# A change to a kernel

A Trainium2 kernel in raw Bass. Each change is traced through the code before it is run; then its result is given, and at the end why.

## The inputs

From the reference program:

~~~python
kernel_name = 'mk_macaron_d1_jaxref_r8_043eac'
_drawn_inputs = setup_inputs
def setup_inputs(seed: int=0):
    np.random.seed(seed)
    _w = jnp.asarray
    def _L0_attn_setup():
        import jax, jax.numpy as jnp
        import numpy as np
        from jax import lax
        N_EMBD = 128
        N_HEAD = 16
        HEAD_DIM = N_EMBD // N_HEAD
        EPS = 1e-06
        B, T = (4, 256)
        def _feature_map(x):
            return jax.nn.elu(x) + 1.0
        key = jax.random.key(seed)
        ks = jax.random.split(key, 5)
        scale = 1.0 / np.sqrt(N_EMBD)
        return {'x': jax.random.normal(ks[0], (B, T, N_EMBD), jnp.float32), 'W_attn': jax.random.normal(ks[1], (N_EMBD, 3 * N_EMBD), jnp.float32) * scale, 'b_attn': jax.random.normal(ks[2], (3 * N_EMBD,), jnp.float32) * 0.01, 'W_proj': jax.random.normal(ks[3], (N_EMBD, N_EMBD), jnp.float32) * scale, 'b_proj': jax.random.normal(ks[4], (N_EMBD,), jnp.float32) * 0.01}
    _L0_attn_in = _L0_attn_setup()
    def _L0_ffn_setup():
        import jax, jax.numpy as jnp
        import numpy as np
        B, S = (4, 64)
        H = 128
        I = 352
        E = 8
        K = 2
        IS = 176
        key = jax.random.key(seed)
        ks = jax.random.split(key, 8)
        def init(k, shape, fan_in):
            return (jax.random.normal(k, shape, jnp.float32) / np.sqrt(fan_in)).astype(jnp.float32)
        return {'hidden_states': jax.random.normal(ks[0], (B, S, H), jnp.float32), 'gate_w': init(ks[1], (H, E), H), 'Wg': init(ks[2], (E, H, I), H), 'Wu': init(ks[3], (E, H, I), H), 'Wd': init(ks[4], (E, I, H), I), 'Sg': init(ks[5], (H, IS), H), 'Su': init(ks[6], (H, IS), H), 'Sd': init(ks[7], (IS, H), IS)}
    _L0_ffn_in = _L0_ffn_setup()
    _d = {'L0_attn_x': _L0_attn_in['x'], 'L0_attn_W_attn': _L0_attn_in['W_attn'], 'L0_attn_b_attn': _L0_attn_in['b_attn'], 'L0_attn_W_proj': _L0_attn_in['W_proj'], 'L0_attn_b_proj': _L0_attn_in['b_proj'], 'L0_ffn_gate_w': _L0_ffn_in['gate_w'], 'L0_ffn_Wg': _L0_ffn_in['Wg'], 'L0_ffn_Wu': _L0_ffn_in['Wu'], 'L0_ffn_Wd': _L0_ffn_in['Wd'], 'L0_ffn_Sg': _L0_ffn_in['Sg'], 'L0_ffn_Su': _L0_ffn_in['Su'], 'L0_ffn_Sd': _L0_ffn_in['Sd']}
    _x0 = _d['L0_attn_x']
    _d['L0_attn_x'] = jax.random.normal(jax.random.fold_in(jax.random.key(seed), 1), (32, 256, 128), dtype=_x0.dtype)
    del _x0
    return _d
def setup_inputs(seed=0):
    import zlib
    import numpy as np
    out = dict(_drawn_inputs(seed))
    spreads = {}
    factors = {'L0_attn_b_attn': 3.526, 'L0_attn_b_proj': 3.795}
    for name, (base, spread) in spreads.items():
        noise = np.random.default_rng([zlib.crc32(name.encode()), seed]).standard_normal(out[name].shape)
        drawn = base * np.exp(spread * noise) if base else spread * noise
        out[name] = jnp.asarray(drawn.astype(out[name].dtype))
    for name, factor in factors.items():
        out[name] = (out[name] * factor).astype(out[name].dtype)
    return out
~~~

## The kernel

This version passes the check below. Parts that the changes do not touch are left out, as marked.

~~~python
# ... lines 1 to 3 stand in the diff
F32, F16, I32, U32 = mybir.dt.float32, mybir.dt.float16, mybir.dt.int32, mybir.dt.uint32
ALU = mybir.AluOpType
ACT = mybir.ActivationFunctionType
AX = mybir.AxisListType
P = 128
D = 128
E = 8
K = 2
FI = 352
# ... lines 13 to 16 left out
NJ = 4
GT = NJ * TILE
NG = T // GT
HEADS, HD = 16, 8
BLK = 256
HALVES = BLK // P
NBLK = T * K // BLK + E
NC = 3
FP = NC * P
SC = 2
UNITS = SC * 2
SW = FS // SC
REGION = T + BLK
ROWS = E * REGION + E * BLK
# ... lines 31 to 36 stand in the diff
PHASES = 5
LAST = 4
def macaron(nc, x, w_attn, b_attn, w_proj, b_proj, gate_w, wg, wu, wd, sg, su, sd, out):
    ctx = ExitStack()
    with ctx:
        def sb(name, shape, dt=F32):
            return ctx.enter_context(nc.sbuf_tensor(name, shape, dt))
        def ps(name, shape, dt=F32):
            return ctx.enter_context(nc.psum_tensor(name, shape, dt))
        def sem(name):
            return ctx.enter_context(nc.semaphore(name))
# ... lines 48 to 50 left out
        PR = sb("PR", [P, NG * NJ * K])
        WG = sb("WG", [P, 2, E * FP], F16)
        WU = sb("WU", [P, 2, E * FP], F16)
        WD = sb("WD", [P, 2, E * NC * D], F16)
        GW = sb("GW", [P, 2, E], F16)
        SGW = sb("SGW", [P, 2, FS], F16)
        SUW = sb("SUW", [P, 2, FS], F16)
        SDW = sb("SDW", [P, 2, SC * D], F16)
        AW = sb("AW", [P, 2, 3 * D], F16)
        PW = sb("PW", [P, 2, D], F16)
# ... lines 61 to 64 left out
        def reused(pattern, **sizes):
            n, at = 1, taken[0]
            for size in sizes.values():
                n *= size
            taken[0] += n
            return space[:, at:at + n].rearrange(pattern, **sizes)
        small_w = sb("small_w", [P, 2 * FS + SC * D + 4 * D + E])
        bias_f = sb("bias_f", [P, 4 * D])
        bias_l = sb("bias_l", [P, 4 * D], F16)
        bias = sb("bias", [P, 4 * D], F16)
# ... lines 75 to 80 stand in the diff
        ones32 = sb("ones32", [P, P])
        expert_no = sb("expert_no", [P, NJ, E])
        block_no = sb("block_no", [P, NBLK])
        base = sb("base", [P, E])
        base_i = sb("base_i", [P, E], I32)
        region0 = sb("region0", [P, E])
        pad_rows = sb("pad_rows", [P, HALVES, WORDS])
# ... lines 88 to 95 left out
        xT = [sb(f"xT{u}", [P, 2, GT], F16) for u in range(2)]
        lg = sb("lg", [P, NJ, E])
        top = sb("top", [P, NJ, E])
        which = sb("which", [P, NJ, E], U32)
        margin = sb("margin", [P, NJ])
        pick = sb("pick", [P, K, NJ, E])
        chosen = sb("chosen", [P, NJ, E], F16)
# ... lines 103 to 110 left out
        shT = sb("shT", [SW, 2, SC, GT], F16)
# ... lines 112 to 121 left out
        eT = [sb(f"eT{u}", [P, 2, BLK], F16) for u in range(2)]
        esil = [sb(f"esil{u}", [P, NC * BLK]) for u in range(2)]
        eh32 = [sb(f"eh32{u}", [P, NC * BLK]) for u in range(2)]
        ehT = [sb(f"ehT{u}", [P, 2, NC, BLK], F16) for u in range(2)]
        ey = [sb(f"ey{u}", [P, HALVES, D]) for u in range(2)]
        second = sb("second", [P, 2, HALVES])
        places = sb("places", [P, NBLK * HALVES])
        eidx = [sb(f"eidx{u}", [P, HALVES], U32) for u in range(2)]
        carrier = sb("carrier", [P, 2])
        Y = [reused("p (k j d) -> p k j d", k=K, j=NJ, d=D) for u in range(2)]
# ... lines 132 to 138 stand in the diff
        kv = reused("p (q a w) -> p q a w", q=2, a=2, w=KVW)
        prod = sb("prod", [P, 2, KVW])
# ... lines 141 to 147 stand in the diff
        PSUM = ps("PSUM", [P, 8 * 512])
        def bank(n, m=1):
            return PSUM[:, 512 * n:512 * (n + m)]
# ... lines 151 to 156 stand in the diff
        PE_T = bank(7).bitcast(F16)
        PE_Y = bank(6)
        s_small_weights, s_first_tokens, s_tokens = sem("s_small_weights"), sem("s_first_tokens"), sem("s_tokens")
        s_filled, s_constants, s_weights_low, s_weights_high = sem("s_filled"), sem("s_constants"), sem("s_weights_low"), sem("s_weights_high")
        s_expert_weights, s_bias_zeroed = [sem(f"s_expert_weights{w}") for w in range(3)], sem("s_bias_zeroed")
        s_phase = sem("s_phase")
        s_norm_high, s_norm_low, s_norm_turned, s_xT = sem("s_norm_high"), sem("s_norm_low"), sem("s_norm_turned"), sem("s_xT")
        s_logits, s_chosen, s_positions, s_placed_rows = sem("s_logits"), sem("s_chosen"), sem("s_positions"), sem("s_placed_rows")
        s_margin, s_tanh = sem("s_margin"), sem("s_tanh")
        s_shared_products, s_shared_silu, s_shared_hidden, s_shared_high, s_shared_low, s_shared_out, s_shared_added = (
            sem("s_shared_products"), sem("s_shared_silu"), sem("s_shared_hidden"), sem("s_shared_high"), sem("s_shared_low"), sem("s_shared_out"), sem("s_shared_added"))
        s_scattered = [sem("s_scattered0"), sem("s_scattered1")]
        s_row_ends, s_padded = sem("s_row_ends"), sem("s_padded")
        s_block_rows = [sem("s_block_rows0"), sem("s_block_rows1")]
        s_block_turned, s_block_T, s_block_products, s_block_silu, s_block_hidden, s_block_high, s_block_low, s_block_out, s_block_results, s_block_places = (
            sem("s_block_turned"), sem("s_block_T"), sem("s_block_products"), sem("s_block_silu"), sem("s_block_hidden"), sem("s_block_high"), sem("s_block_low"),
            sem("s_block_out"), sem("s_block_results"), sem("s_block_places"))
        s_carrier = sem("s_carrier")
        s_results = [sem("s_results0"), sem("s_results1")]
        s_Y = [sem("s_Y0"), sem("s_Y1")]
        s_YL = [sem(f"s_YL{u}") for u in range(LAST)]
        s_combined, s_weighed, s_deviations = sem("s_combined"), sem("s_weighed"), sem("s_deviations")
# ... lines 179 to 186 stand in the diff
                eng.wait_ge(s, v)
        def phase_end(eng, n):
            eng.drain().then_inc(s_phase, 1)
            eng.wait_ge(s_phase, PHASES * n)
        def pairs(eng, first, last, step, tail=2):
            step(first, 0)
            step(first + 1, 1)
            with eng.Fori(0, (last - first - 2 - tail) // 2) as i:
                step(i * 2 + (first + 2), 0)
                step(i * 2 + (first + 3), 1)
            for n in range(last - tail, last):
# ... lines 198 to 217 left out
        def _(sp):
# ... lines 219 to 243 left out
            def pads(f):
                wait(sp, s_row_ends, f + 1)
# ... lines 246 to 252 left out
            def load_block(f):
                def step(n, u):
                    m = n - f * NBLK
                    wait(sp, s_block_T, n - 1)
                    wait(sp, s_block_places, n - 1)
# ... lines 258 to 263 left out
            def load_results(g, u):
                wait(sp, s_combined, g - 1)
# ... lines 266 to 293 left out
        @block.gpsimd
        def _(pool):
            pool.memset(bias_f[:, :], 0.0)
            pool.drain().then_inc(s_bias_zeroed, 1)
            pool.memset(ones16[:, :], 1.0)
            pool.memset(rows_a[:, :], 0.0)
# ... lines 300 to 313 stand in the diff
            pool.affine_select(out=upto[:, :], in_=ones32[:, :], compare_op=ALU.is_ge, fill=0.0, base=0,
                               pattern=[[1, P]], channel_multiplier=-1)
            pool.affine_select(out=is_row[:, :], in_=is_row[:, :], compare_op=ALU.not_equal, fill=1.0, base=0,
                               pattern=[[-1, 2]], channel_multiplier=1)
            pool.iota(expert_no[:, :, :], [[0, NJ], [1, E]], base=0, channel_multiplier=0,
                      allow_small_or_imprecise_dtypes=True)
            pool.iota(block_no[:, :], [[1, NBLK]], base=0, channel_multiplier=0,
                      allow_small_or_imprecise_dtypes=True)
            pool.iota(region0[:, :], [[REGION, E]], base=0, channel_multiplier=0,
                      allow_small_or_imprecise_dtypes=True)
            for u in range(2):
                pool.iota(row[u][:, :, WORDS - 2], [[TILE, NJ]], base=u * GT, channel_multiplier=1,
                          allow_small_or_imprecise_dtypes=True)
            pool.drain().then_inc(s_constants, 1)
            def scatter(n, u):
                pool.wait_ge(s_placed_rows, n + 1)
                pool.tensor_tensor(dstc[:, :, :], dstf[u][:, :, :],
                                   ones32[:, 0:K * NJ].rearrange("p (k j) -> p k j", k=K), ALU.mult)
# ... lines 332 to 338 left out
            def results(n, u):
                pool.wait_ge(s_block_results, n + 1)
                pool.tensor_tensor(carrier[:, u:u + 1], ones32[:, 0:1], ones32[:, 0:1], ALU.mult).then_inc(s_carrier, 1)
                for h in range(HALVES):
                    pool.indirect_dma_start(result, bass.IndirectOffsetOnAxis(ap=eidx[u][:, h:h + 1], axis=0),
                                            ey[u][:, h, :], None, bounds_check=K * T - 1, oob_is_err=False
                                            ).then_inc(s_results[u], 16)
            def low(n, dst, slot, high, s_high, s_low):
                pool.wait_ge(s_high, n + 1)
# ... lines 348 to 356 stand in the diff
                for k in range(K):
                    pool.tensor_tensor(X3(g), X3(g), Y[u][:, k, :, :], ALU.add)
                    last = pool.drain()
                last.then_inc(s_combined, 1)
            def row_low(n, u):
                low(n, row[u][:, :, D // 2:D].bitcast(F16), slot(n, u), row[u][:, :, 0:D // 2].bitcast(F16), s_norm_high, s_norm_low)
            for f in range(2):
# ... lines 364 to 366 left out
                else:
                    def step(m, u, route, attend, ready, settle):
                        if attend:
                            outer(m + 1, 1, 0)
                        if ready and not (isinstance(m, int) and m in (-2, NG - 3)):
# ... lines 372 to 376 left out
                        if ready:
                            low(m + 2, xa[:, 1, :, :], 1, xa[:, 0, :, :], s_attn_high, s_attn_low)
                        if settle:
                            scatter(m + (NG - 1), 1 - u)
                        if ready:
                            outer(m + 2, 0, 0)
                            outer(m + 2, 0, 1)
                    for q in range(2):
                        pool.memset(val[:, q, :, :, HD:VD], 1.0)
# ... lines 386 to 394 left out
        def _(act):
            def part(dst, src):
                act.activation(dst, src, ACT.Copy, scale=float(2 ** SWT))
            def expert_weights(n):
                act.wait_ge(s_expert_weights[n], 16 if n < 2 else 16 * NC)
                if n < 2:
                    W = (WG, WU)[n]
                    part(W[:, 0, :].rearrange("p (e i) -> p e i", e=E)[:, :, 0:FI],
                         expert_w[n][:, 0:E * FI].rearrange("p (e i) -> p e i", e=E))
                else:
                    v, w = (a.rearrange("p (e c h) -> p e c h", e=E, c=NC) for a in (expert_w[2][:, :], WD[:, 0, :]))
                    part(w[:, :, 0:NC - 1, :], v[:, :, 0:NC - 1, :])
                    part(w[0:FI - 2 * P, :, NC - 1, :], v[0:FI - 2 * P, :, NC - 1, :])
                act.drain().then_inc(s_weights_high, 1)
            def normalize(slot, g):
                xs = X3(g)
                for j in range(NJ):
                    act.activation(xn[:, slot, j, :], xs[:, j, :], ACT.Identity, scale=rstd[:, slot, j:j + 1],
                                   bias=shift[:, slot, j:j + 1])
# ... lines 414 to 417 left out
            def high(n, u):
                wait(act, s_scattered[u], (n - u) * (16 * K * NJ // 2))
                act.activation(row[u][:, :, 0:D // 2].bitcast(F16), xn[:, slot(n, u), :, :], ACT.Copy).then_inc(s_norm_high, 1)
            def evacuate(n, u):
                act.wait_ge(s_norm_turned, n + 1)
                act.activation(xT[u][:, :, :], PT[:, :].rearrange("p (a t) -> p a t", a=2), ACT.Copy).then_inc(s_xT, 1)
            def shared_silu(n, c, h):
                act.wait_ge(s_shared_products, n * UNITS + (c * 2 + h + 1))
                act.activation(ssil[:, c, h * GT // 2:(h + 1) * GT // 2], PG[h][0:SW, 0:GT // 2], ACT.Silu,
                               scale=2.0 ** -(SX + SWT)).then_inc(s_shared_silu, 1)
            def shared_high(n):
                act.wait_ge(s_shared_hidden, n * UNITS + UNITS)
                wait(act, s_shared_out, n)
                act.activation(shT[:, 0, :, :], sh32[:, :, :], ACT.Copy).then_inc(s_shared_high, 1)
            def tanh(n):
                act.wait_ge(s_margin, n + 1)
                act.activation(th[:, :], margin[:, :], ACT.Tanh, scale=0.5 * 2.0 ** -(SX + SWT)).then_inc(s_tanh, 1)
            def norm_high(m):
                act.wait_ge(s_deviations, m + (NG + 1))
                normalize(1, m)
                act.activation(xa[:, 0, :, :], xn[:, 1, :, :], ACT.Copy).then_inc(s_attn_high, 1)
# ... lines 439 to 451 stand in the diff
                    for j in range(NJ):
                        last = act.activation(Y[u][:, k, j, :], Y[u][:, k, j, :], ACT.Copy,
                                              scale=PR[:, cols(g, NJ * K, j * K + k, 1)])
                last.then_inc(s_weighed, 1)
            def weigh_last(g, u):
                act.wait_ge(s_YL[u], (g - u) * (16 * K // LAST) + 16 * K)
                for j in range(NJ):
                    last = act.activation(YL[u][:, 1, j, :], YL[u][:, 1, j, :], ACT.Copy,
# ... lines 460 to 470 stand in the diff
                               scale=2.0 ** -(SX + SWT)).then_inc(s_block_silu, 1)
            def hi(n, u):
                act.wait_ge(s_block_hidden, n + 1)
                act.activation(ehT[u][:, 0, :, :], eh32[u][:, :].rearrange("p (c t) -> p c t", c=NC), ACT.Copy
                               ).then_inc(s_block_high, 1)
            def results(n, u):
                act.wait_ge(s_block_out, n + 1)
                wait(act, s_results[u], res_value(n, u))
                wait(act, s_carrier, n - 1)
                act.activation(eidx[u][:, :], places[:, cols(n - ffn[0] * NBLK, HALVES)], ACT.Copy)
                act.activation(ey[u][:, :, :], PE_Y[:, 0:BLK].rearrange("p (h d) -> p h d", h=HALVES), ACT.Copy,
                               scale=0.5 * 2.0 ** -(SH + SWT)).then_inc(s_block_results, 1)
# ... lines 483 to 520 left out
            def streams(m, u, route, attend, ready, settle):
                n = m + NG
                if ready and not (isinstance(m, int) and m in (-2, NG - 3)):
# ... lines 524 to 531 left out
                if ready:
                    norm_high(m + 2)
                if route:
                    evacuate(n, u)
                if settle:
                    for h in range(2):
                        shared_silu(n - 1, 1, h)
                if ready:
                    norm_evacuate(m + 2)
                if settle:
# ... lines 542 to 552 stand in the diff
            o = 0
            for w, n in ((GW, E), (SGW, FS), (SUW, FS), (AW, 3 * D), (PW, D)):
                part(w[:, 0, :], small_w[:, o:o + n])
                o += n
            part(SDW[0:SW, 0, :], small_w[0:SW, o:o + SC * D])
            act.activation(bias[:, :], bias_f[:, :], ACT.Copy, scale=2.0 ** SBIAS)
            act.drain().then_inc(s_weights_high, 1)
# ... lines 560 to 575 left out
        def _(pe):
# ... lines 577 to 580 left out
            def transpose_group(src, s):
                for part in range(2):
                    for j in range(NJ):
                        mm = pe.transpose(PT[:, part * GT + j * P:part * GT + (j + 1) * P], src(part, j), ident[:, :])
                mm.then_inc(s, 1)
            def transposes(n, u, m=None):
                pe.wait_ge(s_norm_low, n + 1)
                if m is None:
                    wait(pe, s_xT, n)
                else:
                    pe.wait_ge(s_yaT, m + 1)
                transpose_group(lambda part, j: row[u][:, j, part * D // 2:(part + 1) * D // 2].bitcast(F16), s_norm_turned)
            def logits(n, u):
                pe.wait_ge(s_xT, n + 1)
                for j in range(NJ):
                    t = slice(j * P, (j + 1) * P)
                    for a, b in ((0, 0), (0, 1), (1, 0), (1, 1)):
                        mm = pe.matmul(PL[:, j * E:(j + 1) * E], xT[u][:, a, t], GW[:, b, :], start=(a + b == 0), stop=(a + b == 2))
                mm.then_inc(s_logits, 1)
            def gate_up(n, u, c, h, last=False):
                i = c * 2 + h
                if c == 1 or ffn[0] == 0 or last:
                    wait(pe, s_shared_hidden, n * UNITS + (i - 1))
# ... lines 604 to 606 left out
                product(PG[h][0:SW, 0:GT // 2], [SGW[:, 0, w], SGW[:, 1, w]], xh)
                product(PG[h][0:SW, GT // 2:GT], [SUW[:, 0, w], SUW[:, 1, w]], xh).then_inc(s_shared_products, 1)
            def positions(n):
# ... lines 610 to 613 left out
                for d in range(1, NJ + 1):
                    mm = pe.matmul(pos[:, d * E:(NJ + 1) * E], ones16[:, :], ch[:, 0:(NJ + 1 - d) * E], start=False,
                                   stop=(d == NJ), skip_group_check=True)
                mm.then_inc(s_positions, 1)
            def down(n, m=None):
                pe.wait_ge(s_shared_low, n + 1)
                if m is None:
                    wait(pe, s_shared_added, n)
                else:
                    pe.wait_ge(s_attention_added, m + 1)
                for j in range(NJ):
                    t = slice(j * P, (j + 1) * P)
                    for c in range(SC):
                        h = slice(c * D, (c + 1) * D)
                        mm = product(PO[:, j * D:(j + 1) * D], [shT[:, 0, c, t], shT[:, 1, c, t]],
                                     [SDW[0:SW, 0, h], SDW[0:SW, 1, h]], start=(c == 0), stop=(c == SC - 1))
                mm.then_inc(s_shared_out, 1)
            def attention_transposes(m):
                pe.wait_ge(s_attn_low, m + 1)
                if not isinstance(m, int) or m > 1:
                    pe.wait_ge(s_xT, m + (NG - 1))
                transpose_group(lambda part, j: xa[:, part, j, :], s_attn_turned)
            def qkv_products(m, q, a):
                j = 2 * q + a
                if q == 0:
                    pe.wait_ge(s_xaT, m + 1)
# ... lines 640 to 648 stand in the diff
                        ).then_inc(s_qkv_products, 1)
            def running_sums(m, q, a):
                j = 2 * q + a
                pe.wait_ge(s_outer, m * NJ + (j + 1))
                wait(pe, s_sums_read, m * NJ + j)
                for lo, hi in ((0, 512 - KV0), (512 - KV0, 1024 - KV0), (1024 - KV0, KVW)):
                    mm = pe.matmul(PKV[:, lo:hi], upto[:, :], kv[:, q, a, lo:hi], start=True, stop=(a == 0))
                    if a:
# ... lines 657 to 666 stand in the diff
                    pe.wait_ge(s_shared_added, m + (NG - 1))
                for j in range(NJ):
                    t = slice(j * P, (j + 1) * P)
                    pe.matmul(PO[:, j * D:(j + 1) * D], rows_p[:, :], bias[:, 3 * D:4 * D], start=True, stop=False)
                    mm = product(PO[:, j * D:(j + 1) * D], [yaT[:, 0, t], yaT[:, 1, t]], [PW[:, 0, :], PW[:, 1, :]],
                                 start=False)
                mm.then_inc(s_projected, 1)
            def block_transposes(n, u):
                pe.wait_ge(s_block_rows[u], (n - u) * 8 + 16)
                wait(pe, s_block_T, n)
                for part in range(2):
                    for h in range(HALVES):
                        at = part * BLK + h * P
                        mm = pe.transpose(PE_T[:, at:at + P],
                                          xe[u][:, h, part * D // 2:(part + 1) * D // 2].bitcast(F16), ident[:, :])
                mm.then_inc(s_block_turned, 1)
# ... lines 683 to 686 left out
            def block_gate_up(n, u, e):
                pe.wait_ge(s_block_T, n + 1)
                wait(pe, s_block_hidden, n - 1)
                for W, o in ((WG, 0), (WU, NC * BLK)):
                    for c in range(NC):
                        w = [W[:, a, bass.ds(e * FP + c * P, P)] for a in range(2)]
                        at = 1536 * u + o + c * BLK
                        mm = product(PSUM[:, at:at + BLK], w, [eT[u][:, 0, :], eT[u][:, 1, :]])
                mm.then_inc(s_block_products, 1)
            def block_down(n, u, e):
                pe.wait_ge(s_block_low, n + 1)
                wait(pe, s_block_results, n)
                for h in range(HALVES):
                    t = slice(h * P, (h + 1) * P)
                    for c in range(NC):
                        w = [WD[:, a, bass.ds(e * (NC * D) + c * D, D)] for a in range(2)]
                        mm = product(PE_Y[:, h * D:(h + 1) * D], [ehT[u][:, 0, c, t], ehT[u][:, 1, c, t]], w,
                                     start=(c == 0), stop=(c == NC - 1))
                mm.then_inc(s_block_out, 1)
# ... lines 706 to 726 left out
            def keep_warm(count):
                for _ in range(count):
                    pe.matmul(bank(0)[:, 0:3 * D], ident[:, :], AW[:, 0, :], start=True, stop=True)
# ... lines 730 to 741 left out
                        gate_up(n + 1, 1 - u, 0, h)
                    keep_warm(6)
            def streams(m, u, route, attend, ready, settle):
                n = m + NG
                if attend:
                    running_sums(m + 1, 0, 1)
# ... lines 748 to 754 stand in the diff
                    keep_warm(8)
                    running_sums(m + 1, 1, 0)
                if settle:
                    for h in range(2):
                        gate_up(n - 1, 1 - u, 1, h)
                if route:
# ... lines 761 to 764 left out
                if ready:
# ... lines 766 to 770 left out
                if ready:
# ... lines 772 to 780 left out
                if attend:
                    y_transposes(m + 1, ready)
                if ready:
# ... lines 784 to 802 left out
        def _(dve):
            def low(dst, src, high, scale):
                return dve.scalar_tensor_tensor(out=dst, in0=src, scalar=float(2 ** scale), in1=high,
                                                op0=ALU.mult, op1=ALU.subtract)
# ... lines 807 to 813 left out
            def expert_weights(n):
                dve.wait_ge(s_weights_high, n + 2)
                if n < 2:
                    W = (WG, WU)[n]
                    low(e3(W[:, 1, :], FI), expert_w[n][:, 0:E * FI].rearrange("p (e i) -> p e i", e=E), e3(W[:, 0, :], FI), SWT)
                else:
                    v, h, l = (a.rearrange("p (e c h) -> p e c h", e=E, c=NC) for a in (expert_w[2][:, :], WD[:, 0, :], WD[:, 1, :]))
                    low(l[:, :, 0:NC - 1, :], v[:, :, 0:NC - 1, :], h[:, :, 0:NC - 1, :], SWT)
                    q = FI - 2 * P
                    low(l[0:q, :, NC - 1, :], v[0:q, :, NC - 1, :], h[0:q, :, NC - 1, :], SWT)
# ... lines 824 to 830 left out
            def deviations(count):
                v, y, a = var[:, :, :], rstd[:, :, :], newton[:, :, :]
                dve.drain()
                dve.tensor_scalar(v, mv[:, :, :, 1], EPS_LN, 2.0 ** (-2 * SX), ALU.add, ALU.mult)
# ... lines 835 to 837 left out
                dve.tensor_scalar(y.bitcast(I32), a.bitcast(I32), -1.0, float(0x5f3759df), ALU.mult, ALU.add)
                dve.drain()
                for _ in range(3):
                    dve.tensor_tensor(a, y, y, ALU.mult)
                    dve.drain()
                    dve.scalar_tensor_tensor(out=a, in0=a, scalar=-0.5, in1=v, op0=ALU.mult, op1=ALU.mult)
                    dve.drain()
                    dve.scalar_tensor_tensor(out=y, in0=a, scalar=1.5, in1=y, op0=ALU.add, op1=ALU.mult)
                    dve.drain()
                dve.scalar_tensor_tensor(out=shift[:, :, :], in0=mv[:, :, :, 0], scalar=-1.0, in1=y, op0=ALU.mult,
                                         op1=ALU.mult).then_inc(s_deviations, count)
            def choose(n, u, g):
# ... lines 850 to 859 left out
                dve.tensor_tensor(pick[:, :, :, :],
                                  expert_no[:, :, :].rearrange("p (k j) e -> p k j e", k=1).to_broadcast([P, K, NJ, E]),
                                  which[:, :, 0:K].rearrange("p j (k e) -> p k j e", e=1).to_broadcast([P, K, NJ, E]),
                                  ALU.is_equal)
                dve.tensor_copy(row[u][:, :, WORDS - 1], which[:, :, 0])
                if not isinstance(n, int) or n >= 2:
                    dve.tensor_scalar(row[u][:, :, WORDS - 2], row[u][:, :, WORDS - 2], float(2 * GT), None, ALU.add)
                dve.drain()
                dve.tensor_tensor(chosen[:, :, :], pick[:, 0, :, :], pick[:, 1, :, :], ALU.add).then_inc(s_chosen, 1)
            def place(n, u, g):
                dve.wait_ge(s_positions, n + 1)
                pos = PL[:, 64:64 + (NJ + 1) * E].rearrange("p (j e) -> p j e", j=NJ + 1)
                bj = base[:, :].rearrange("p (j e) -> p j e", j=1).to_broadcast([P, NJ, E])
                dve.tensor_tensor(posb[:, :, :], pos[:, 0:NJ, :], bj, ALU.add)
                dve.drain()
                dve.tensor_tensor(base[:, :], base[:, :], pos[:, NJ, :], ALU.add)
                pb = posb[:, :, :].rearrange("p (k j) e -> p k j e", k=1).to_broadcast([P, K, NJ, E])
                dve.tensor_tensor(pk[:, :, :, :], pick[:, :, :, :], pb, ALU.mult)
                dve.drain()
                dve.tensor_reduce(dstf[u][:, :, :], pk[:, :, :, :], AX.X, ALU.add).then_inc(s_placed_rows, 1)
            def probabilities(n, g):
                dve.wait_ge(s_tanh, n + 1)
                pr = PR[:, cols(g, NJ * K)].rearrange("p (j k) -> p j k", k=K)
                for k in range(K):
                    dve.tensor_scalar(pr[:, :, k], th[:, :], 0.5 - k, 0.5, ALU.mult, ALU.add)
            def shared(n, c, h):
                dve.wait_ge(s_shared_silu, n * UNITS + (c * 2 + h + 1))
                t = slice(h * GT // 2, (h + 1) * GT // 2)
                dve.scalar_tensor_tensor(out=sh32[:, c, t], in0=PG[h][0:SW, GT // 2:GT], scalar=2.0 ** (SH - SX - SWT),
                                         in1=ssil[:, c, t], op0=ALU.mult, op1=ALU.mult).then_inc(s_shared_hidden, 1)
            def shared_low(n):
                dve.wait_ge(s_shared_high, n + 1)
                low(shT[:, 1, :, :], sh32[:, :, :], shT[:, 0, :, :], 0).then_inc(s_shared_low, 1)
            def shared_add(n, g):
                dve.wait_ge(s_shared_out, n + 1)
                xg = X[:, cols(g, GT)]
                dve.scalar_tensor_tensor(out=xg, in0=PO[:, :], scalar=0.5 * 2.0 ** -(SH + SWT), in1=xg,
                                         op0=ALU.mult, op1=ALU.add).then_inc(s_shared_added, 1)
            def ends():
                dve.drain()
                dve.tensor_copy(base_i[:, :], base[:, :]).then_inc(s_row_ends, 1)
            def tables():
                dve.tensor_tensor(nb[:, :], base[:, :], region0[:, :], ALU.subtract)
                dve.drain()
                dve.tensor_scalar(nb[:, :], nb[:, :], float(BLK - 1), None, ALU.add)
# ... lines 905 to 912 left out
                for e in range(1, E):
                    dve.drain()
                    dve.tensor_tensor(cum[:, e:e + 1], cum[:, e - 1:e], nb[:, e:e + 1], ALU.add)
                dve.drain()
                dve.tensor_tensor(past[:, :, :], block_no[:, :].rearrange("p (b e) -> p b e", e=1).to_broadcast([P, NBLK, E]),
                                  cum[:, :].rearrange("p (b e) -> p b e", b=1).to_broadcast([P, NBLK, E]), ALU.is_ge)
                dve.drain()
                dve.tensor_reduce(eb[:, :], past[:, :, :], AX.X, ALU.add)
                dve.drain()
                dve.tensor_tensor(past[:, :, :], past[:, :, :],
                                  nb[:, :].rearrange("p (b e) -> p b e", b=1).to_broadcast([P, NBLK, E]), ALU.mult)
                dve.drain()
                dve.tensor_reduce(startb[:, :], past[:, :, :], AX.X, ALU.add)
# ... lines 926 to 928 left out
                dve.tensor_scalar(startb[:, :], eb[:, :], float(REGION), None, ALU.mult)
                dve.drain()
                dve.scalar_tensor_tensor(out=rowf[:, :], in0=rowf[:, :], scalar=float(BLK), in1=startb[:, :],
                                         op0=ALU.mult, op1=ALU.add)
                dve.tensor_scalar(eb[:, :], eb[:, :], float(E - 1), None, ALU.min)
# ... lines 934 to 936 left out
                dve.tensor_copy(base[:, :], region0[:, :])
            def block_mult(n, u):
                dve.wait_ge(s_block_silu, n + 1)
                at = 1536 * u + NC * BLK
                dve.scalar_tensor_tensor(out=eh32[u][:, :], in0=PSUM[:, at:at + NC * BLK], scalar=2.0 ** (SH - SX - SWT),
                                         in1=esil[u][:, :], op0=ALU.mult, op1=ALU.mult).then_inc(s_block_hidden, 1)
            def block_in(n, u, m):
                dve.wait_ge(s_block_turned, n + 1)
                dve.tensor_copy(eT[u][:, :, :], PE_T[:, 0:2 * BLK].rearrange("p (a t) -> p a t", a=2)).then_inc(s_block_T, 1)
                dve.tensor_scalar(second[:, u, :], xe[u][:, :, WORDS - 1], eb[:, bass.ds(m, 1)], float(T),
                                  ALU.not_equal, ALU.mult)
                dve.drain()
                dve.tensor_tensor(places[:, cols(m, HALVES)], second[:, u, :], xe[u][:, :, WORDS - 2], ALU.add).then_inc(s_block_places, 1)
            def block_low(n, u):
                dve.wait_ge(s_block_high, n + 1)
                low(ehT[u][:, 1, :, :], eh32[u][:, :].rearrange("p (c t) -> p c t", c=NC), ehT[u][:, 0, :, :], 0
# ... lines 953 to 972 left out
            def combine_first(g):
                dve.wait_ge(s_Y[g], 16 * K)
                xs = X3(g)
                for k in range(K):
                    for j in range(NJ):
                        dve.scalar_tensor_tensor(out=xs[:, j, :], in0=Y[g][:, k, j, :],
                                                 scalar=PR[:, cols(g, NJ * K, j * K + k, 1)], in1=xs[:, j, :],
                                                 op0=ALU.mult, op1=ALU.add)
                    last = dve.drain()
                last.then_inc(s_combined, 1)
            def combine_last(g, u):
                dve.wait_ge(s_YL[u], (g - u) * (16 * K // LAST) + 16 * K)
                xs = X3(g)
                for j in range(NJ):
                    dve.scalar_tensor_tensor(out=xs[:, j, :], in0=YL[u][:, 0, j, :], scalar=PR[:, cols(g, NJ * K, j * K, 1)],
                                             in1=xs[:, j, :], op0=ALU.mult, op1=ALU.add)
                dve.drain()
# ... lines 990 to 1010 stand in the diff
                dve.tensor_tensor(y32[:, :, :].rearrange("p j (h i) -> p j h i", h=HEADS), num[:, :, :, 0:HD],
                                  rden[:, :, :].rearrange("p j (h i) -> p j h i", i=1).to_broadcast([P, NJ, HEADS, HD]),
# ... lines 1013 to 1019 stand in the diff
                dve.scalar_tensor_tensor(out=xg, in0=PO[:, :], scalar=2.0 ** -(SY + SWT), in1=xg, op0=ALU.mult,
                                         op1=ALU.add).then_inc(s_attention_added, 1)
                dve.drain()
            dve.wait_ge(s_first_tokens, 32)
            def row_low(n, u):
                dve.wait_ge(s_norm_high, n + 1)
                dve.tensor_tensor(row[u][:, :, D // 2:D].bitcast(F16), xn[:, slot(n, u), :, :],
                                  row[u][:, :, 0:D // 2].bitcast(F16), ALU.subtract).then_inc(s_norm_low, 1)
# ... lines 1028 to 1065 left out
            for w, n in ((GW, E), (SGW, FS), (SUW, FS), (AW, 3 * D), (PW, D)):
                low(w[:, 1, :], small_w[:, o:o + n], w[:, 0, :], SWT)
                o += n
            low(SDW[0:SW, 1, :], small_w[0:SW, o:o + SC * D], SDW[0:SW, 0, :], SWT)
            low(bias_l[:, :], bias_f[:, :], bias[:, :], SBIAS)
            dve.drain()
            dve.tensor_scalar(bias_l[:, :], bias_l[:, :], is_row[:, 1:2], None, ALU.mult)
# ... lines 1073 to 1078 stand in the diff
            pairs(dve, 0, NG, first_ffn, tail=4)
            shared_low(NG - 1)
            tables()
            shared_add(NG - 1, NG - 1)
            phase_end(dve, 1)
            experts(0)
            phase_end(dve, 2)
            def streams(m, u, route, attending, ready, settle):
# ... lines 1087 to 1089 left out
                if route or ready:
# ... lines 1091 to 1093 left out
                if attending:
# ... lines 1095 to 1103 left out
                if attending:
# ... lines 1105 to 1110 left out
                if settle:
                    shared_low(n - 1)
                    if end:
                        tables()
                if attending:
                    attend(m + 1, 1, 1)
# ... lines 1117 to 1128 stand in the diff
                if ready:
                    attend(m + 2, 0, 0)
                if attending:
                    attention_add(m + 1)
            ffn[0] = 1
            for u in range(2):
                dve.tensor_scalar(row[u][:, :, WORDS - 2], row[u][:, :, WORDS - 2], float(-T), None, ALU.add)
# ... lines 1136 to 1146 left out
def kernel(**inputs):
    import numpy as _np
    import concourse.bacc as _bacc
    from concourse import mybir as _mybir
    from concourse.bass_utils import run_bass_kernel_spmd as _run
# ... lines 1152 to 1163 left out
~~~

## The check

Each version is built for the chip and then run in the instruction-level simulator with its race detector on. The run must end, and the outputs must be finite and agree with the reference within bounds. A version can fail by a data race, a semaphore race, a deadlock, NaN or inf, wrong values, a read of memory that it has not written, or a refusal by the build. The simulator fills memory that was never written with NaN and refuses most reads of bytes that still belong to an earlier tile. The race detector takes semaphore waits and drains, with what follows from them, as order. Queue order serves between TensorE's matmuls and transposes, except in the row-tile case below; on another engine it does not order a compute instruction's write after an earlier compute instruction's read, whatever the distance. It also counts as data races, when nothing orders them, two engines on one PSUM bank and 32-partition quadrant, reads included; two matmuls from different row tiles of one tiling mode into one bank and quadrant; and two Pool instructions in which different Q7 cores both read or both write the same 16 partitions, the cores being counted from each operand's start partition. A wait on an engine's compute instruction covers its earlier compute instructions. Most reads of SBUF or PSUM bytes last written under another tensor's name are refused, padding included.

## Change 1, to the kernel above

~~~diff
--- before.py
+++ after.py
@@ -1,3 +1,4 @@
+import math
 from contextlib import ExitStack
 import concourse.bass as bass
 from concourse import mybir
@@ -31,6 +32,8 @@
 WORDS = 130
 NOTOK = float(1 << 20)
 SX, SWT, SH, SY, SBIAS = 10, 8, 2, 4, 10
+SF = SX + SWT
+ONE_ROW = 32
 EPS_LN, EPS_DEN = 1e-5, 1e-6
 VD = HD + 1
 KVW = HEADS * HD * VD
@@ -75,6 +78,8 @@
         rows_a = sb("rows_a", [P, P], F16)
         rows_p = sb("rows_p", [P, P], F16)
         ident = sb("ident", [P, P], F16)
+        ident32 = sb("ident32", [P, P])
+        exp_shift = sb("exp_shift", [P, 1])
         before = sb("before", [P, P], F16)
         ones16 = sb("ones16", [P, P], F16)
         upto = sb("upto", [P, P])
@@ -132,7 +137,6 @@
         YL = [space[:, u * K * GT:(u + 1) * K * GT].rearrange("p (k j d) -> p k j d", k=K, j=NJ) for u in range(LAST)]
         xa = sb("xa", [P, 2, NJ, D], F16)
         xaT = sb("xaT", [P, 2, GT], F16)
-        relu = reused("p (q a d) -> p q a d", q=2, a=2, d=2 * D)
         expo = sb("expo", [P, 2, 2, 2 * D])
         qk = sb("qk", [P, 2, 2, 2 * D])
         val = sb("val", [P, 2, 2, HEADS, VD])
@@ -141,7 +145,6 @@
         num = reused("p (j h v) -> p j h v", j=NJ, h=HEADS, v=VD)
         rden = sb("rden", [P, NJ, HEADS])
         y32 = reused("p (j d) -> p j d", j=NJ, d=D)
-        ya = sb("ya", [P, 2, NJ, D], F16)
         yaT = sb("yaT", [P, 2, GT], F16)
         is_row = sb("is_row", [P, 2])
         ffn = [0]
@@ -151,6 +154,8 @@
         PT = bank(0).bitcast(F16)
         PL = bank(1)
         PG = [bank(2), bank(3)]
+        PQKV = bank(2, 2).rearrange("p (a c) -> p a c", a=2)
+        PT32 = bank(0)
         PO = bank(4)
         KV0 = (3 * 512 - KVW) // 2
         PKV = bank(5, 3)[:, KV0:KV0 + KVW]
@@ -179,8 +184,8 @@
         s_attn_high, s_attn_low, s_attn_turned, s_xaT = sem("s_attn_high"), sem("s_attn_low"), sem("s_attn_turned"), sem("s_xaT")
         s_qkv_products, s_qkv_parts, s_features, s_outer, s_running_sums, s_sums_read = (
             sem("s_qkv_products"), sem("s_qkv_parts"), sem("s_features"), sem("s_outer"), sem("s_running_sums"), sem("s_sums_read"))
-        s_y, s_y_high, s_y_low, s_y_turned, s_yaT, s_projected, s_attention_added = (
-            sem("s_y"), sem("s_y_high"), sem("s_y_low"), sem("s_y_turned"), sem("s_yaT"), sem("s_projected"), sem("s_attention_added"))
+        s_y, s_y_high, s_y_turned, s_yaT, s_projected, s_attention_added = (
+            sem("s_y"), sem("s_y_high"), sem("s_y_turned"), sem("s_yaT"), sem("s_projected"), sem("s_attention_added"))
         s_stored = sem("s_stored")
         def wait(eng, s, v):
             if not isinstance(v, int) or v > 0:
@@ -300,14 +305,18 @@
             pool.memset(rows_p[:, :], 0.0)
             pool.memset(ones32[:, :], 1.0)
             pool.memset(ident[:, :], 0.0)
+            pool.memset(ident32[:, :], 0.0)
+            pool.memset(exp_shift[:, :], SF * math.log(2.0) - 1.0)
             pool.memset(is_row[:, :], 0.0)
             pool.memset(pad_rows[:, :, :], 0.0)
             pool.drain()
             pool.memset(pad_rows[:, :, WORDS - 2:WORDS - 1], NOTOK)
-            pool.memset(rows_a[0:2, :], 2.0 ** (SX + SWT - SBIAS))
+            pool.memset(rows_a[0:2, :], 2.0 ** (SF - SBIAS))
             pool.memset(rows_p[0:2, :], 2.0 ** (SY + SWT - SBIAS))
             pool.drain().then_inc(s_filled, 1)
             pool.affine_select(out=ident[:, :], in_=ident[:, :], compare_op=ALU.not_equal, fill=1.0, base=0,
+                               pattern=[[-1, P]], channel_multiplier=1)
+            pool.affine_select(out=ident32[:, :], in_=ident32[:, :], compare_op=ALU.not_equal, fill=1.0, base=0,
                                pattern=[[-1, P]], channel_multiplier=1)
             pool.affine_select(out=before[:, :], in_=ones16[:, :], compare_op=ALU.is_gt, fill=0.0, base=0,
                                pattern=[[1, P]], channel_multiplier=-1)
@@ -348,9 +357,9 @@
                 pool.tensor_tensor(dst, xn[:, slot, :, :], high, ALU.subtract).then_inc(s_low, 1)
             def outer(m, q, a):
                 pool.wait_ge(s_features, m * 2 + (q + 1))
-                k4 = qk[:, q, a, D:2 * D].rearrange("p (h i j) -> p h i j", h=HEADS, j=1).to_broadcast([P, HEADS, HD, VD])
-                v4 = val[:, q, a, :, :].rearrange("p h (i j) -> p h i j", i=1).to_broadcast([P, HEADS, HD, VD])
-                pool.tensor_tensor(kv[:, q, a, :].rearrange("p (h i j) -> p h i j", h=HEADS, i=HD), k4, v4, ALU.mult
+                k4 = qk[:, q, a, D:2 * D].rearrange("p (h j i) -> p h j i", h=HEADS, j=1).to_broadcast([P, HEADS, VD, HD])
+                v4 = val[:, q, a, :, :].rearrange("p h (j i) -> p h j i", i=1).to_broadcast([P, HEADS, VD, HD])
+                pool.tensor_tensor(kv[:, q, a, :].rearrange("p (h j i) -> p h j i", h=HEADS, j=VD), k4, v4, ALU.mult
                                    ).then_inc(s_outer, 1)
             def combine(g, u):
                 pool.wait_ge(s_weighed, g - 1)
@@ -439,13 +448,13 @@
             def norm_evacuate(m):
                 act.wait_ge(s_attn_turned, m + 1)
                 act.activation(xaT[:, :, :], PT[:, :].rearrange("p (a t) -> p a t", a=2), ACT.Copy).then_inc(s_xaT, 1)
-            def features(m, q, a):
-                act.wait_ge(s_qkv_products, m * NJ + (2 * q + a + 1))
-                z = PG[a]
-                act.activation(relu[:, q, a, :], z[:, 0:2 * D], ACT.Relu, scale=2.0 ** -(SX + SWT))
-                act.activation(expo[:, q, a, :], z[:, 0:2 * D], ACT.Exp, scale=2.0 ** -(SX + SWT))
-                act.activation(val[:, q, a, :, 0:HD], z[:, 2 * D:3 * D].rearrange("p (h j) -> p h j", h=HEADS), ACT.Copy,
-                               scale=2.0 ** -(SX + SWT)).then_inc(s_qkv_parts, 1)
+            def features(m, q):
+                act.wait_ge(s_qkv_products, m * NJ + (2 * q + 2))
+                act.activation(expo[:, q, :, :], PQKV[:, :, 0:2 * D], ACT.Exp, scale=2.0 ** -SF, bias=exp_shift[:, :])
+                for a in range(2):
+                    last = act.activation(val[:, q, a, :, 0:HD], PG[a][:, 2 * D:3 * D].rearrange("p (h j) -> p h j", h=HEADS),
+                                          ACT.Copy, scale=2.0 ** -SF)
+                last.then_inc(s_qkv_parts, 1)
             def weigh(g, u):
                 act.wait_ge(s_Y[u], (g - u) * (16 * K // 2) + 16 * K)
                 for k in range(K):
@@ -460,11 +469,8 @@
                                           scale=PR[:, cols(g, NJ * K, j * K + 1, 1)])
                 last.then_inc(s_weighed, 1)
             def y_high(m):
-                act.wait_ge(s_y, m + 1)
-                act.activation(ya[:, 0, :, :], y32[:, :, :], ACT.Copy, scale=float(2 ** SY)).then_inc(s_y_high, 1)
-            def y_evacuate(m):
                 act.wait_ge(s_y_turned, m + 1)
-                act.activation(yaT[:, :, :], PT[:, :].rearrange("p (a t) -> p a t", a=2), ACT.Copy).then_inc(s_yaT, 1)
+                act.activation(yaT[:, 0, :], PT32[:, :], ACT.Copy, scale=float(2 ** SY)).then_inc(s_y_high, 1)
             def silu(n, u):
                 act.wait_ge(s_block_products, n + 1)
                 act.activation(esil[u][:, :], PSUM[:, 1536 * u:1536 * u + 768], ACT.Silu,
@@ -542,11 +548,9 @@
                     shared_high(n - 1)
                 if ready:
                     for q in range(2):
-                        for a in range(2):
-                            features(m + 2, q, a)
+                        features(m + 2, q)
                 if attend:
                     y_high(m + 1)
-                    y_evacuate(m + 1)
             ffn[0] = 0
             act.wait_ge(s_small_weights, 16 * 11)
             act.wait_ge(s_weights_low, 1)
@@ -640,9 +644,11 @@
                     if not isinstance(m, int) or m > 2:
                         pe.wait_ge(s_shared_hidden, (m + (NG - 2)) * UNITS)
                     else:
-                        wait(pe, s_qkv_parts, m * NJ)
+                        wait(pe, s_qkv_parts, m * 2)
+                        wait(pe, s_features, m * 2)
                 else:
-                    pe.wait_ge(s_qkv_parts, m * NJ + (a + 1))
+                    pe.wait_ge(s_qkv_parts, m * 2 + 1)
+                    pe.wait_ge(s_features, m * 2 + 1)
                 t = slice(j * P, (j + 1) * P)
                 pe.matmul(PG[a][:, 0:3 * D], rows_a[:, :], bias[:, 0:3 * D], start=True, stop=False)
                 product(PG[a][:, 0:3 * D], [xaT[:, 0, t], xaT[:, 1, t]], [AW[:, 0, :], AW[:, 1, :]], start=False
@@ -657,10 +663,12 @@
                         mm = pe.matmul(PKV[:, lo:hi], ones32[:, :], kv[:, q, 0, lo:hi], start=False, stop=True)
                 mm.then_inc(s_running_sums, 1)
             def y_transposes(m, ready):
-                pe.wait_ge(s_y_low, m + 1)
+                pe.wait_ge(s_y, m + 1)
                 if ready:
                     pe.wait_ge(s_xaT, m + 2)
-                transpose_group(lambda part, j: ya[:, part, j, :], s_y_turned)
+                for j in range(NJ):
+                    mm = pe.transpose(PT32[:, j * P:(j + 1) * P], y32[:, j, :], ident32[:, :])
+                mm.then_inc(s_y_turned, 1)
             def project(m):
                 pe.wait_ge(s_yaT, m + 1)
                 if not isinstance(m, int) or m > 1:
@@ -748,7 +756,8 @@
                 if settle:
                     last = isinstance(m, int) and m >= NG - 1
                     if not last:
-                        pe.wait_ge(s_qkv_parts, (m + 1) * NJ + NJ)
+                        pe.wait_ge(s_qkv_parts, (m + 1) * 2 + 2)
+                        pe.wait_ge(s_features, (m + 1) * 2 + 2)
                     for h in range(2):
                         gate_up(n - 1, 1 - u, 0, h, last=last)
                 if attend:
@@ -990,21 +999,21 @@
                 dve.wait_ge(s_weighed, g + (NG - 1))
                 dve.tensor_tensor(xs, xs, YL[u][:, 1, :, :], ALU.add).then_inc(s_combined, 1)
             def features(m, q):
-                dve.wait_ge(s_qkv_parts, m * NJ + (2 * q + 2))
-                dve.scalar_tensor_tensor(out=qk[:, q, :, :], in0=expo[:, q, :, :], scalar=1.0, in1=relu[:, q, :, :],
-                                         op0=ALU.min, op1=ALU.add).then_inc(s_features, 1)
+                dve.wait_ge(s_qkv_parts, m * 2 + (q + 1))
+                dve.scalar_tensor_tensor(out=qk[:, q, :, :], in0=expo[:, q, :, :], scalar=2.0 ** SF, in1=PQKV[:, :, 0:2 * D],
+                                         op0=ALU.min, op1=ALU.max).then_inc(s_features, 1)
             def attend(m, q, a):
                 j = 2 * q + a
                 dve.wait_ge(s_running_sums, m * NJ + (j + 1))
-                q4 = qk[:, q, a, 0:D].rearrange("p (h i j) -> p h i j", h=HEADS, j=1).to_broadcast([P, HEADS, HD, VD])
-                dve.tensor_tensor(prod[:, a, :].rearrange("p (h i j) -> p h i j", h=HEADS, i=HD),
-                                  PKV[:, :].rearrange("p (h i j) -> p h i j", h=HEADS, i=HD), q4, ALU.mult).then_inc(s_sums_read, 1)
-                dve.drain()
-                dve.tensor_reduce(num[:, j, :, :], prod[:, a, :].rearrange("p (h i j) -> p h j i", h=HEADS, i=HD),
+                q4 = qk[:, q, a, 0:D].rearrange("p (h j i) -> p h j i", h=HEADS, j=1).to_broadcast([P, HEADS, VD, HD])
+                dve.tensor_tensor(prod[:, a, :].rearrange("p (h j i) -> p h j i", h=HEADS, j=VD),
+                                  PKV[:, :].rearrange("p (h j i) -> p h j i", h=HEADS, j=VD), q4, ALU.mult).then_inc(s_sums_read, 1)
+                dve.drain()
+                dve.tensor_reduce(num[:, j, :, :], prod[:, a, :].rearrange("p (h j i) -> p h j i", h=HEADS, j=VD),
                                   AX.X, ALU.add)
             def divide(m):
                 dve.drain()
-                dve.tensor_scalar(rden[:, :, :], num[:, :, :, HD], EPS_DEN, None, ALU.add)
+                dve.tensor_scalar(rden[:, :, :], num[:, :, :, HD], EPS_DEN * 4.0 ** SF, None, ALU.add)
                 dve.drain()
                 dve.reciprocal(rden[:, :, :], rden[:, :, :])
                 dve.drain()
@@ -1013,7 +1022,7 @@
                                   ALU.mult).then_inc(s_y, 1)
             def y_low(m):
                 dve.wait_ge(s_y_high, m + 1)
-                low(ya[:, 1, :, :], y32[:, :, :], ya[:, 0, :, :], SY).then_inc(s_y_low, 1)
+                low(yaT[:, 1, :], PT32[:, :], yaT[:, 0, :], SY).then_inc(s_yaT, 1)
             def attention_add(m):
                 dve.wait_ge(s_projected, m + 1)
                 xg = X[:, cols(m, GT)]
@@ -1073,6 +1082,8 @@
             dve.drain()
             dve.scalar_tensor_tensor(out=bias[:, :], in0=bias[:, :], scalar=is_row[:, 0:1], in1=bias_l[:, :],
                                      op0=ALU.mult, op1=ALU.add)
+            dve.memset(bias[ONE_ROW:ONE_ROW + 1, 0:2 * D], 2.0 ** SBIAS)
+            dve.memset(rows_a[ONE_ROW:ONE_ROW + 1, :], 2.0 ** (SF - SBIAS))
             dve.drain().then_inc(s_weights_low, 1)
             dve.tensor_copy(base[:, :], region0[:, :])
             row_low(0, 0)
@@ -1117,12 +1128,11 @@
                     divide(m + 1)
                 if ready:
                     features(m + 2, 0)
-                if attending:
-                    y_low(m + 1)
-                if ready:
                     features(m + 2, 1)
                 if settle:
                     shared_add(n - 1, m - 1)
+                if attending:
+                    y_low(m + 1)
                 if ready and not (isinstance(m, int) and m == NG - 3):
                     dve.wait_ge(s_combined, m + 4)
                     moments(1, m + 3)
~~~

### Trace

1. The diff in order.
- Imports `math`; adds `SF = 18` and `ONE_ROW = 32`.
- New tiles `ident32` [P,P] and `exp_shift` [P,1]; `relu` and `ya` go.
- Views `PQKV` (banks 2 and 3) and `PT32` (bank 0, fp32).
- Semaphore `s_y_low` goes.
- Pool fills `ident32` and `exp_shift`; one more in-place `affine_select`.
- `outer` lays `kv` out as (h j i).
- ACT `features(m, q)` handles both banks; one `s_qkv_parts` per q.
- `y_high` now reads `PT32` and writes `yaT[:, 0]`; `y_evacuate` goes.
- PE waits for qkv products and gate_up change to `m * 2` counts, with `s_features` added.
- `y_transposes` takes fp32 `y32` into bank 0.
- DVE `features` reads `PQKV`; `attend` and `divide` follow the layout and scale; `y_low` reads `PT32`.
- DVE setup adds memsets on `bias[32:33, 0:256]` and `rows_a[32:33, :]`.
- `y_low` moves after `shared_add`.

2. Arithmetic of the features. The extra contraction row adds 2^(SF-SBIAS) * 2^SBIAS = 2^8 * 2^10 = 2^18 to columns 0:256, so the bank holds (x+1)*2^18. The exponential is exp(x + 1 + 18 ln 2 - 1) = 2^18 e^x. Then max(min(2^18 e^x, 2^18), (x+1)2^18) gives x+1 for positive x, and e^x for negative x since e^x >= x+1. That is elu+1 times 2^18. Numerator and denominator both carry 4^18, and `EPS_DEN * 4.0 ** SF` matches. The values 2^10 and 2^8 are exact in F16. The value columns 2D:3D receive nothing from row 32, provided it is zero there: `bias` row 32 comes out of the `is_row` products, and `is_row` is 1 only on rows 0 and 1. Values hold.

3. Layout. `kv` is (h, j, i) with j=9 and i=8, 1152 columns in all. `k4` is [P,16,1,8] broadcast on j, `v4` is [P,16,9,1] broadcast on i. In `attend`, `q4` broadcasts on j and the reduce runs over i, leaving (h, j), which fits `num[:, j, :, :]`. Denominator at j=8 comes from the ones column of `val`. Consistent.

4. Are banks 2 and 3 shared by two engines at once? For m=0, q=0, ACT waits `s_qkv_products` >= 2, so both banks are written. It reads both and its last `val` copy raises `s_qkv_parts` to 1. DVE waits for 1, then reads both and raises `s_features` to 1. PE for q=1 waits `s_qkv_parts` >= 1 and `s_features` >= 1. ACT for q=1 waits products >= 4, DVE waits parts >= 2. For m=1, q=0, PE waits 2 and 2. With shared work between, `gate_up` waits `(m + 1) * 2 + 2` on both, and the next q=0 waits `s_shared_hidden`. Closed, and the overwriting of `expo` is covered by the same waits.

5. Bank 0. `y_transposes(m)` waits `s_y` >= m+1, and `s_xaT` >= m+2 when ready, so the earlier F16 contents have been read. ACT reads on `s_y_turned`, then DVE reads on `s_y_high`, so they do not meet in the bank. `s_yaT` now comes from DVE after both reads. `transposes` waits `s_yaT` >= m+1, and so does `project`. The exact place of `keep_warm` relative to `project` rests partly on unprinted lines; nothing printed shows a conflict. fp32 input, fp32 identity and fp32 PSUM output agree.

6. Could the moved `y_low` stop the run? DVE now does `divide`, `features` 0 and 1, `shared_add`, `y_low`, `attention_add`. ACT does `features` for both q before `y_high`, so it needs no DVE `y_low`. PE q=1 needs `s_features` of q=0, which DVE reaches after `divide(m+1)`; that needs the running sums of m+1. `shared_add(n - 1)` needs `down(n - 1)`, whose printed waits are `s_shared_low` and an attention count of the preceding group. No cycle appears in the printed lines.

7. Constants. `exp_shift` and `ident32` are filled by Pool before a drain; `ident32` is finished before the drain that raises `s_constants`. `low` in `y_low` has one PSUM input and one SBUF input, legal on the Vector engine. Memsets at partition 32 start on a quadrant boundary and touch SBUF only. `y32` is written on DVE and read by PE after `s_y`; the next `divide` follows running sums which PE issues after the transposes.

8. The setup memsets. Their neighbours on DVE are:
`dve.drain()`
`dve.scalar_tensor_tensor(out=bias[:, :], in0=bias[:, :], ...)`
`dve.memset(bias[ONE_ROW:ONE_ROW + 1, 0:2 * D], 2.0 ** SBIAS)`
`dve.memset(rows_a[ONE_ROW:ONE_ROW + 1, :], ...)`
`dve.drain().then_inc(s_weights_low, 1)`.
The first instruction reads and writes all 128 partitions of `bias`, columns 0:512. The second writes partition 32, columns 0:256. Is there a drain or wait between them? None: the drain before covers only earlier work, and the drain after comes once both are issued. The overlap is a write after a write and a write after an earlier read of the same bytes, 512 bytes of partition 32. The check takes only drains and waits as order here, and says that on an engine other than TensorE queue order does not order a write after an earlier read. The Trainium skill's page on VectorE (DVE Perf Modes) likewise warns that the pipeline flush between two Vector instructions is no data-visibility fence. Nothing closes this.

9. `rows_a[32, :]` was zeroed by Pool before `s_filled`; DVE uses `is_row`, also from Pool, just above, so some wait on Pool must stand in the left-out setup. PE's use follows `s_weights_low` by intent. Nothing certain arises there.

10. Weighing. Scaling, layout, counts and bank handovers trace clean. The unordered pair on `bias` partition 32 is certain on every schedule and lies in setup, before any attention product. The values would probably be right, so the race detector is what would object. The forecast is a data race between `scalar_tensor_tensor` and the `memset` of `bias`.

Verdict before the run: it fails with a data race (chance of passing: 8 in 100).

### Result

The version failed with a data race.

~~~text
RaceCondition: Single-core race (core 0)
WRITE(bias) without proper synchronization with prior op WRITE(bias) which is DVE instruction #42, but this WRITE is only synchronized with DVE instructions through #41.
Prior Instruction I-6295 : DVE TensorScalarPtr out=[dt.float16@bias_set:[[512, 128], [1, 512]]] in=[dt.float16@bias_set:[[512, 128], [1, 512]], dt.float32@is_row_set:[[2, 128], [1, 1]], dt.float16@bias_l_set:[[512, 128], [1, 512]]] op0=AluOpType.mult reverse0=False op1=AluOpType.add reverse1=False apply_transpose=False is_tensor_scalar_addr=False is_scalar_tensor_tensor=True is_tensor_tensor_scan=False negate_second_output=False 
Current Instruction I-6296 : DVE Memset out=[dt.float16@bias_set+16384:[[512, 1], [1, 256]]] mode=Const constant=25600 
~~~

## Trying a fix

Step 8 found this fault. The message's prior write, DVE instruction #42 (I-6295), is the `scalar_tensor_tensor` over all 128 partitions of `bias`; I-6296 is the `memset` of 256 columns at offset 16384, which is row 32 of 512 columns, ordered only through #41. A drain must stand between them.

~~~diff
--- before.py
+++ after.py
@@ -1083,4 +1083,5 @@
             dve.scalar_tensor_tensor(out=bias[:, :], in0=bias[:, :], scalar=is_row[:, 0:1], in1=bias_l[:, :],
                                      op0=ALU.mult, op1=ALU.add)
+            dve.drain()
             dve.memset(bias[ONE_ROW:ONE_ROW + 1, 0:2 * D], 2.0 ** SBIAS)
             dve.memset(rows_a[ONE_ROW:ONE_ROW + 1, :], 2.0 ** (SF - SBIAS))
~~~

The added drain completes `scalar_tensor_tensor` before row 32 of `bias` is overwritten, and the drain that raises `s_weights_low` still publishes both memsets. No count or space changes. The `memset` of `rows_a` touches another tensor, filled by Pool before `s_filled`. The remaining risk is a second fault that setup hid: the handovers of `PT32`, of `PQKV` or of `yaT` in the attention stream, part of which rests on lines left out. Chance of passing: 77 in 100.

The patched version passed the check.

The run confirms that one drain was all this check still asked for; the patched version was not run on a chip. The patch cures the fault and keeps the whole change, giving up only any overlap of the two instructions. "A drain must stand between them" is too narrow: a wait on a semaphore raised by `scalar_tensor_tensor` would also serve.

## Why change 1 failed

The deciding rule comes from the check's text: only semaphore waits and drains, with what follows from them, count as order on the Vector engine. Before the change, nothing wrote `bias` between the full write and the drain that raises `s_weights_low`.

On the chip, the VectorE page's model of held instructions in the Trainium skill applies. The memset's output starts in quadrant 1, while the last SBUF output started in quadrant 0, so the memset starts only when every earlier Vector instruction has finished. By that model, which the page says no vendor document describes, only the checker objects, and the drain makes explicit an order already present. No chip run shows it.

The trace in hindsight. The trace's forecast of a data race was right, and step 8 decided it. The recount agrees: 256 F16 columns are 512 bytes, SF is 18, and 16 * 9 * 8 is 1152.

Step 8 stopped at the page's warning on visibility and did not apply its rule for a changed start quadrant, which for this pair bears on the chip only. Step 10's view that the values would probably be right was a guess without that rule.

Steps 5, 6 and 9 rested partly on left-out lines. The patched version differs by one drain, so the check accepts the layout, scaling, waits and moved `y_low` there. That settles nothing about the chip.

To carry over. When a write is added over bytes that an earlier instruction on the same Vector engine writes or reads, look for a drain between the two, or a wait that covers the earlier one, since the existing drains may stand only before and after the pair. For harm on a chip, also compare the start quadrants under the VectorE page's model of held instructions.
